# A change to a kernel

A Trainium2 kernel in raw Bass. Each change is traced through the code before it is run; then its result is given, and at the end why.

## The inputs

The reference program's inputs, by name, type and shape:

~~~text
L0_attn_a_x: float32 [4, 1024, 512]
L0_attn_a_Wqkv: float32 [512, 1536]
L0_attn_a_bqkv: float32 [1536]
L0_attn_a_Wo: float32 [512, 512]
L0_attn_a_bo: float32 [512]
L0_attn_b_W_in: float32 [5152, 512]
L0_attn_b_conv_w: float32 [4608, 1, 4]
L0_attn_b_conv_b: float32 [4608]
L0_attn_b_z_bias: float32 [512]
L0_attn_b_D: float32 [32]
L0_attn_b_W_out: float32 [512, 512]
L0_ffn_Wr: float32 [512, 8]
L0_ffn_br: float32 [8]
L0_ffn_Wd: float32 [8, 512, 16]
L0_ffn_bd: float32 [8, 16]
L0_ffn_Wu: float32 [8, 16, 512]
L0_ffn_bu: float32 [8, 512]
~~~

## The kernel

This version passes the check below. Parts that the changes do not touch are left out, as marked.

~~~python
from contextlib import ExitStack
import concourse.bass as bass
from concourse import mybir
F32 = mybir.dt.float32
F32R = mybir.dt.float32r
BF16 = mybir.dt.bfloat16
ALU = mybir.AluOpType
ACT = mybir.ActivationFunctionType
AX = mybir.AxisListType
P = 128
NB = 4
L = 1024
D = 512
TT = L // P
HALF = TT // 2
KT = D // P
HB = 512
HEADS, HS = 16, 32
GROUPS = HEADS * HS // P
SCALE = float(HS) ** -0.5
ORDER = [(0, 0), (0, 3), (0, 2), (0, 1), (1, 0), (1, 7), (1, 6), (1, 5), (1, 4), (1, 1), (1, 2), (1, 3)]
UNITS = len(ORDER)
SCORE_BANK = [2, 4, 2] + [4] * 7 + [2, 4]
BANK_FREE = [-1, 0, 1, 2, 4, 5, 6, 7, 8, 9, 3, 10]
AHEAD = [{2: (0, 1, 2, 3), 3: (4, 5), 4: (6, 7), 5: (8, 9, 10, 11), 6: (12, 13), 7: (14, 15)}] * 2
TURN_AT = 9
MAX_BANK = [0, 1, 2, 3, 0, 2, 0, 2]
MAX_FREE = [-1, -1, 0, 0, 2, 4, 5, 6]
PROJECT_AT = (4, 6, 8, 10)
def span(u):
    c, s = ORDER[u]
    t0 = max(c * HB, s * P)
    return c, s, t0, (c + 1) * HB - t0
NEG = -1.0e30
STACK = 3 * HS
E, R = 8, 16
ER = E * R
ZC = ER + E
BONUS = 3.0 * (1.0 - 1 / 1250)
NH, NS, HD = 32, 64, 16
PAIRS = NH // 2
CONV_TILES = (D + 2 * NH * NS) // P
Z_TILE = CONV_TILES
A_ROW = (CONV_TILES + KT) * P
TAPS = 4
XZ_BANK = [0, 2, 4, 2, 0, 2, 4, 2]
NC = L // P
EPS = 1e-5
WIN = 256
class Signal:
    def __init__(self, sem, per):
        self.sem, self.per = sem, per
    def wait(self, eng, n, k):
        eng.wait_ge(self.sem, n * self.per + (k + 1))
class Chain:
    def __init__(self, eng, sem, per, n):
        self.eng, self.sem, self.per, self.n, self.k = eng, sem, per, n, 0
    def done(self, ins):
        self.k += 1
        ins.then_inc(self.sem, 1)
    def wait(self):
        self.eng.wait_ge(self.sem, self.n * self.per + self.k)
    def link(self, ins):
        self.done(ins)
        self.wait()
    def end(self):
        assert self.k == self.per, (self.sem, self.k, self.per)
def bc(ap, axis, n):
    a = ap.unsqueeze(axis)
    s = list(a.shape)
    s[axis] = n
    return a.broadcast_to(s)
def hybrid_layer(nc, x, Wqkv, bqkv, Wo, bo, W_in, conv_w, conv_b, z_bias, Dskip, W_out,
                 Wr, br, Wd, bd, Wu, bu, out):
    with ExitStack() as ctx:
        def sb(name, shape, dt=F32, at=ctx):
            return at.enter_context(nc.sbuf_tensor(name, shape, dt))
        def sem(name):
            return ctx.enter_context(nc.semaphore(name))
        def signal(name, per):
            return Signal(sem(name), per)
        in_dram = nc.dram_tensor("in_t", (CONV_TILES + KT, P, KT * P), F32, kind="Internal").ap()
        wout_dram = nc.dram_tensor("wout_t", (P, KT * D), F32, kind="Internal").ap()
        X = sb("X", [P, TT, D])
# ... lines 85 to 99 left out
        after = sb("after", [P, P], F32R)
        onesr = sb("onesr", [P, P], F32R)
        ones = sb("ones", [P, P])
        before = sb("before", [P, E, E])
# ... lines 104 to 122 left out
        ps = ctx.enter_context(nc.psum_tensor("ps", [P, 8, HB], F32))
# ... lines 124 to 159 left out
        w_add = signal("w_add", TT)
# ... lines 161 to 182 left out
        g_exp = signal("g_exp", 2)
# ... lines 184 to 187 left out
        u_add = signal("u_add", TT)
        al_pe = signal("al_pe", TT)
        al_dve = signal("al_dve", TT)
# ... lines 191 to 242 left out
        SIGNALS_OF = {
# ... lines 244 to 251 left out
        def start(eng, name):
            for s in SIGNALS_OF[name]:
                eng.sem_inc(s.sem, 1)
        def barrier(eng, b):
            eng.sem_inc(s_tick, 1)
            eng.drain().then_inc(s_bar, 1)
            eng.wait_ge(s_bar, b * 5 + 10)
            eng.sem_inc(s_tick, 1)
        def first_barrier(eng):
            eng.drain().then_inc(s_bar, 1)
            eng.wait_ge(s_bar, 5)
            eng.sem_inc(s_tick, 1)
# ... lines 264 to 271 left out
        with ExitStack() as c:
            V = sb("V", [P, TT, D], at=c)
            VG = sb("VG", [P, TT, P], at=c)
            OT = sb("OT", [P, GROUPS, L], at=c)
# ... lines 276 to 279 left out
            QS = [sb(f"QS{i}", [STACK + 1, 2, L], F32R, at=c) for i in range(2)]
            KS = [sb(f"KS{i}", [STACK + 1, 2, L], F32R, at=c) for i in range(2)]
            EV = [[sb(f"EV{w}{i}", [P, L], F32R, at=c) for i in range(2)] for w in range(2)]
            PR = sb("PR", [P, 2, 2, HB], at=c)
            mneg = sb("mneg", [P, 2, TT], at=c)
            mrow = sb("mrow", [2 * TT, P], F32R, at=c)
            OS = sb("OS", [P, HB], at=c)
# ... lines 287 to 290 left out
            ge_ = sb("ge_", [P, TT, E], at=c)
            gex = sb("gex", [P, TT, E], at=c)
# ... lines 293 to 305 left out
        with ExitStack() as c:
# ... lines 307 to 314 left out
            CD = sb("CD", [P, NC, 2, P], at=c)
# ... lines 316 to 318 left out
            BT = sb("BT", [P, NC, P], at=c)
            LM = sb("LM", [P, 4, HB], at=c)
# ... lines 321 to 323 left out
            XP = sb("XP", [P, NC, 2, 2, HD], at=c)
# ... lines 325 to 331 left out
            SB_ = sb("SB", [P, NC, 2, HD], at=c)
# ... lines 333 to 342 left out
        LOADS = 50
        def stack(eng, hf, which=(0, 1)):
            for hh in range(2):
                j = 2 * hf + hh
                for w in which:
                    for r, part in enumerate(((0, 1, 0), (0, 0, 1))[w]):
                        eng.dma_start((QS, KS)[w][hf][r * HS:(r + 1) * HS, hh, :].bitcast(F32),
                                      EV[w][part][j * HS:(j + 1) * HS, :].bitcast(F32)).then_inc(s_stack[hf][hh], 16)
        @block.sync
        def _(sp):
            def load(dst, src, s=s_load):
                sp.dma_start(dst, src, allow_slow_non_contiguous=True).then_inc(s, 16)
            sp.sem_inc(s_ysave, 64)
            def load_rows(n, par):
                sp.dma_start(rows[:, par, :, :], W_in[bass.ds(n * D, D), :].rearrange("(r p) d -> p r d", p=P)
                             ).then_inc(s_pre_in[par], 16)
# ... lines 359 to 384 left out
            def group_weights(g):
                for w in range(2):
                    sp.dma_start(win_raw[:, 0, w, 1],
                                 Wqkv[:, bass.ds(g * P + w * D, P)].rearrange("(k p) n -> p k n", p=P)).then_inc(s_qkw, 16)
            def first_weights():
                sp.dma_start(wv_raw[:, 1], Wqkv[:, 2 * D:3 * D].rearrange("(k p) n -> p k n", p=P)).then_inc(s_wv, 16)
                group_weights(0)
# ... lines 392 to 402 left out
            with sp.Fori(0, NB) as b:
# ... lines 404 to 410 left out
                def maxima(g, hf):
                    m_act.wait(sp, b * 8 + g * 2 + hf, 1)
                    sp.dma_start(QS[hf][STACK:STACK + 1, :, :].bitcast(F32), mrow[:, :].bitcast(F32)).then_inc(s_mrow[hf], 16)
# ... lines 414 to 431 left out
                def xz_weights(t):
                    r = (0 if t % 2 else Z_TILE) + t // 2
                    sp.dma_start(win_raw[:, t % 2, 0, 1].rearrange("p k n -> p (k n)"), in_dram[r]).then_inc(s_xz[t % 2], 16)
                def pair_weights(j, par, w):
                    sp.dma_start(win_raw[:, par, w, 1].rearrange("p k n -> p (k n)"),
                                 in_dram[bass.ds(j + (KT + w * PAIRS), 1)].rearrange("a p f -> p (a f)")).then_inc(s_bc[par], 16)
# ... lines 438 to 449 left out
                def save_y(j, q):
                    if q == 0:
                        gate.wait(sp, b, m_)
                        sp.sem_inc(s_tick, 1)
                    y_dve.wait(sp, b * PAIRS + j, 1)
                    for c4 in range(4):
                        sp.dma_start(yt[q * 32:(q + 1) * 32, :].rearrange("p (a c l) -> p a c l", a=2, c=4)[:, :, c4, :],
                                     y1[c4 * 32:(c4 + 1) * 32, :, :]).then_inc(s_ysave, 16)
# ... lines 458 to 476 left out
                for t in range(TT):
                    u_add.wait(sp, b * 2 + 1, t + 1)
                    sp.dma_start(out[bass.ds(b, 1), t * P:(t + 1) * P, :].rearrange("a p d -> p (a d)"), X[:, t, :]
                                 ).then_inc(s_out[t], 16)
# ... lines 481 to 485 left out
        def _(pe):
# ... lines 487 to 512 left out
            def three(dst, hi_l, lo_l, hi_r, lo_r, first, last):
                pe.matmul(dst, hi_l, hi_r, start=first, stop=False)
                pe.matmul(dst, hi_l, lo_r, start=False, stop=False)
                return pe.matmul(dst, lo_l, hi_r, start=False, stop=last)
            def turn(n, t):
                ln_xh.wait(pe, n, t + 1)
                if t >= 2:
                    ln_lo.wait(pe, n, t - 1)
                for k in range(KT):
                    i = pe.transpose(ps[:, t % 2, k * P:(k + 1) * P], xh[:, t % 2, k * P:(k + 1) * P], ident[:, :])
                i.then_inc(ln_tp.sem, 1)
            def by_tile(n, product):
                for t in range(TT + 1):
                    if t < TT:
                        turn(n, t)
                    if t >= 1:
                        ln_lo.wait(pe, n, t)
                        product(t - 1, slice((t - 1) * P, t * P))
            def experts(n, f):
                def logits(t, tok):
                    if t >= 2:
                        z_dve.wait(pe, f, t - 1)
                    for k in range(KT):
                        i = three(ps[:, 2 + t % 2, 0:WIN], uh[:, k, tok], ul[:, k, tok],
                                  wdr[:, k, 0:WIN], wdr[:, k, ZC:ZC + WIN], k == 0, k == KT - 1)
                    i.then_inc(z_pe.sem, 1)
                by_tile(n, logits)
                for t in range(TT + 1):
                    if t < TT:
                        if t % HALF == 0:
                            g_w.wait(pe, f, t // HALF + 1)
                        if t >= 2:
                            t_act.wait(pe, f, t - 1)
                        pe.transpose(ps[:, t % 2, 0:P], hg[:, t, :], ident[:, :])
                        pe.transpose(ps[0:3 * E, t % 2, P:2 * P], w3[:, t, :].bitcast(F32), ident[:, :]).then_inc(t_pe.sem, 1)
                    if t >= 1:
                        q = t - 1
                        t_act.wait(pe, f, q + 1)
                        if q >= 4:
                            u_add.wait(pe, f, q - 3)
                        pe.matmul(ps[:, 4 + q % 4, :], hgT[:, q % 2, :], wu[:, :], start=True, stop=False)
                        pe.matmul(ps[:, 4 + q % 4, :], w3T[:, q % 2, :], bu3[:, :], start=False, stop=True).then_inc(u_pe.sem, 1)
            def row_product(product, n, ready_before, ready):
                def part(t, k):
                    return product(ps[:, t % 4, :], k, t * P, k == 0, k == KT - 1)
# ... lines 558 to 564 left out
                for t in range(4, TT):
                    w_add.wait(pe, n, t - 3)
                    for k in range(KT):
                        i = part(t, k)
                    i.then_inc(w_pe.sem, 1)
                w_add.wait(pe, n, TT - 2)
            with pe.Fori(0, NB) as b:
                def values(t, tok):
                    if t == 0:
                        wv_lo.wait(pe, b, 1)
                    if t >= 2:
                        v_done.wait(pe, b, t - 1)
                    for k in range(KT):
                        i = three(ps[:, 2 + t % 2, :], uh[:, k, tok], ul[:, k, tok], wv[:, 0, k, :], wv[:, 1, k, :],
                                  k == 0, k == KT - 1)
                    i.then_inc(v_pe.sem, 1)
                by_tile(b * 4, values)
                def project(g, ch, first=False):
                    w, c = ch // 2, ch % 2
                    if ch == 0:
                        qkw_lo.wait(pe, b * 4 + g, 1)
                    elif not first:
                        pj_lo.wait(pe, b * 4 + g, ch)
                    cols = slice(c * HB, (c + 1) * HB)
                    for k in range(KT):
                        i = three(ps[:, 4 + ch if first else 7, :], win[:, 0, w, 0, k, :], win[:, 0, w, 1, k, :],
                                  uh[:, k, cols], ul[:, k, cols], k == 0, k == KT - 1)
                    i.then_inc(pj.sem, 1)
# ... lines 593 to 609 left out
                def turn_maxima(p):
                    a_max.wait(pe, p, 16)
                    pe.transpose(ps[0:2 * TT, 0, 0:P], mneg[:, :, :].rearrange("p h t -> p (h t)"), ident[:, :]).then_inc(m_pe.sem, 1)
                def scores_b(p, slot, occ, u):
                    c, s, t0, n = span(u)
                    if u == 0:
                        pe.wait_ge(s_mrow[slot], occ * 16 + 16)
                    ex.wait(pe, p, BANK_FREE[u])
                    diag = s * P >= c * HB
                    for hh in range(2):
                        i = pe.matmul(ps[:, SCORE_BANK[u] + hh, 0:n], KS[slot][:, hh, s * P:(s + 1) * P],
                                      QS[slot][:, hh, t0:t0 + n], start=True, stop=not diag)
                        if diag:
                            i = pe.matmul(ps[:, SCORE_BANK[u] + hh, 0:P], identb[:, :], mask_st[:, :], start=False, stop=True)
                    i.then_inc(st_pe.sem, 1)
# ... lines 625 to 671 left out
                row_product(lambda dst, k, t0, first, end:
                            pe.matmul(dst, OT[:, k, t0:t0 + P], wo[:, k, :], start=first, stop=end),
                            b * 2, lambda: o_scaled.wait(pe, b * 8 + 5, 2), lambda: o_scaled.wait(pe, b * 8 + 7, 2))
                experts(b * 4 + 1, b * 2)
                def decay_logits(t, tok):
                    if t >= 2:
                        al_dve.wait(pe, b, t - 1)
                    for k in range(KT):
                        i = three(ps[:, 2 + t % 2, 0:WIN], uh[:, k, tok], ul[:, k, tok],
                                  waw[:, k, 0:WIN], waw[:, k, NH:NH + WIN], k == 0, k == KT - 1)
                    i.then_inc(al_pe.sem, 1)
                by_tile(b * 4 + 2, decay_logits)
                def decays():
                    a_dve.wait(pe, b, 1)
                    for at, lhs in ((0, after), (WIN, onesr)):
                        for part, src in enumerate((ah, al)):
                            i = pe.matmul(ps[:, 6, at:at + NC * NH], lhs[:, :], src[:, :, :].rearrange("p c h -> p (c h)"),
                                          start=(part == 0), stop=(part == 1))
                    i.then_inc(dc_pe.sem, 1)
                def turn_x(t):
                    xz_dve.wait(pe, b, 2 * t + 2)
                    if t >= 1:
                        xt_act.wait(pe, b, t)
                    else:
                        dc_act.wait(pe, b, 1)
                    for c in range(NC):
                        i = pe.transpose(ps[:, 6 + c // 4, (c % 4) * P:(c % 4 + 1) * P],
                                         xT[:, t, c * P:(c + 1) * P], ident[:, :])
                    i.then_inc(xt_pe.sem, 1)
                for t in range(2 * KT):
                    xzw_lo.wait(pe, b, t + 1)
                    if t >= 3 and t != 2:
                        xz_dve.wait(pe, b, t - 1 if t % 2 else t - 3)
                    for c in range(2):
                        for k in range(KT):
                            i = three(ps[:, XZ_BANK[t] + c, :], win[:, t % 2, 0, 0, k, :], win[:, t % 2, 0, 1, k, :],
                                      uh[:, k, c * HB:(c + 1) * HB], ul[:, k, c * HB:(c + 1) * HB], k == 0, k == KT - 1)
                    i.then_inc(xz_pe.sem, 1)
                    if t == 0:
                        decays()
                    elif t % 2 == 0:
                        turn_x(t // 2 - 1)
                def project_half(n, occ, par, w, c, first=False):
                    if w == 0 and c == 0:
                        bcw_lo.wait(pe, n, 1)
                    if c == 0 and not first:
                        bc_dve.wait(pe, n - 1, w + 1)
                    for k in range(KT):
                        i = three(ps[:, 2 * w + c, :], win[:, par, w, 0, k, :], win[:, par, w, 1, k, :],
                                  uh[:, k, c * HB:(c + 1) * HB], ul[:, k, c * HB:(c + 1) * HB],
                                  k == 0, k == KT - 1)
                    if c:
                        i.then_inc(bc_pe.sem, 1)
                def quarter(c):
                    return slice((c % 4) * 32, (c % 4 + 1) * 32), slice((c // 4) * P, (c // 4 + 1) * P)
                def mix(n, par, ahead):
                    def project_ahead(w, c):
                        if ahead is not None:
                            project_half(n + 1, ahead, 1 - par, w, c)
                    def segment(q):
                        seg_pool.wait(pe, n, q + 1)
                        if q == 1:
                            ed_act.wait(pe, n, 1)
                        if q >= 2:
                            seg_act.wait(pe, n, q - 1)
                        for part, src in enumerate((segh, segl)):
                            i = pe.matmul(ps[:, 4 + 3 * (q % 2), :], after[:, :],
                                          src[:, q % 2, :], start=(part == 0), stop=(part == 1))
                        i.then_inc(seg_pe.sem, 1)
                    def inner(q):
                        if q == 0:
                            cd_act.wait(pe, n, 1)
                        if q == 1:
                            dt_act.wait(pe, n, 1)
                        if q >= 2:
                            m_dve.wait(pe, n, q - 1)
                        for c in (2 * q, 2 * q + 1):
                            i = pe.matmul(ps[:, 5 + q % 2, (c % 2) * WIN:(c % 2 + 1) * WIN], Bt[:, par, c * P:(c + 1) * P],
                                          CD[:, c, :, :].rearrange("p h t -> p (h t)"), start=True, stop=True)
                        i.then_inc(g_pe.sem, 1)
# ... lines 752 to 810 left out
                wout_lo.wait(pe, b, 1)
                row_product(lambda dst, k, t0, first, end:
                            three(dst, gh[:, k, t0:t0 + P], gl[:, k, t0:t0 + P], woh[:, k, :], wol[:, k, :], first, end),
                            b * 2 + 1, lambda: gate.wait(pe, b, KT - 1), lambda: gate.wait(pe, b, KT))
                experts(b * 4 + 3, b * 2 + 1)
                barrier(pe, b)
        @block.scalar
        def _(act):
# ... lines 819 to 824 left out
                    for r in range(2):
                        act.wait_ge(s_pre_pe, n * KT + (KT + 1 + r + 1))
                        act.copy(tiles[:, par, r, :], ps[:, par * KT + r, :]).then_inc(s_pre_ca, 1)
            act.wait_ge(s_load, 16 * LOADS)
            act.copy(bu3[:, :], buf[:, :]).then_inc(s_pre_small, 1)
            act.copy(wdr[:, :, 0:ZC], wdf[:, :, :]).then_inc(s_pre_small, 1)
            for k in range(KT):
                act.wait_ge(s_pre_tr, k + 1)
                act.copy(wo[:, k, :], ps[:, k, :]).then_inc(s_pre_act, 1)
            act.wait_ge(s_pre_tr, KT + 1)
            act.copy(waw[:, :, 0:NH], ps[:, 4, 0:KT * NH].rearrange("p (k n) -> p k n", k=KT)).then_inc(s_pre_small, 1)
            first_barrier(act)
            def turn(n):
                for t in range(TT):
                    ln_tp.wait(act, n, t + 1)
                    act.copy(uh[:, :, t * P:(t + 1) * P],
                             ps[:, t % 2, :].rearrange("p (k n) -> p k n", k=KT)).then_inc(ln_hi.sem, 1)
            def experts(n, f):
                turn(n)
                for h in range(2):
                    g_in.wait(act, f, h + 1)
                    act.activation(gex[:, h * HALF:(h + 1) * HALF, :], ge_[:, h * HALF:(h + 1) * HALF, :], ACT.Exp).then_inc(g_exp.sem, 1)
                for t in range(TT):
                    t_pe.wait(act, f, t + 1)
                    if t >= 2:
                        u_pe.wait(act, f, t - 1)
                    act.copy(hgT[:, t % 2, :], ps[:, t % 2, 0:P])
                    act.copy(w3T[:, t % 2, :], ps[0:3 * E, t % 2, P:2 * P]).then_inc(t_act.sem, 1)
            def group_hi(n):
                act.wait_ge(s_qkw, n * 32 + 32)
                act.copy(win[:, 0, :, 0], win_raw[:, 0, :, 1]).then_inc(qkw_hi.sem, 1)
            def wout_split():
                act.wait_ge(s_wout, b * 16 + 16)
                act.copy(woh[:, :, :], wout_raw).then_inc(wout_hi.sem, 1)
            def pair_hi(n, par, occ):
                act.wait_ge(s_bc[par], occ * 32 + 32)
                act.copy(win[:, par, :, 0], win_raw[:, par, :, 1]).then_inc(bcw_hi.sem, 1)
            with act.Fori(0, NB) as b:
# ... lines 863 to 865 left out
                group_hi(b * 4)
                turn(b * 4)
                def project_hi(g, ch, first):
                    w, c = ch // 2, ch % 2
                    if ch == 0 and not first:
                        for i in range(2):
                            for hh in range(2):
                                act.wait_ge(s_stack[i][hh], (b * 4 + g) * 96)
                    pj.wait(act, b * 4 + g, ch + 1)
                    act.sem_inc(s_tick, 1)
                    act.activation(EV[w][0][:, c * HB:(c + 1) * HB], ps[:, 4 + ch if first else 7, :], ACT.Identity,
                                   bias=bqk[:, w * GROUPS:w * GROUPS + 1] if first else
                                   bqk[:, bass.ds(g + w * GROUPS, 1)]).then_inc(pj_hi.sem, 1)
                def maxima(p, prev_slot, prev_occ):
                    m_pe.wait(act, p, 1)
                    if prev_slot is not None:
                        act.wait_ge(s_mrow[prev_slot], prev_occ * 16 + 16)
                    act.copy(mrow[:, :], ps[0:2 * TT, 0, 0:P]).then_inc(m_act.sem, 1)
# ... lines 884 to 888 left out
                for last in (False, True):
                    with (act.Fori(0, GROUPS - 1) if not last else ExitStack()) as i_:
                        g = GROUPS - 1 if last else i_
                        for hf in range(2):
                            p = b * 8 + g * 2 + hf
                            for u in range(UNITS):
                                n = span(u)[3]
                                st_pe.wait(act, p, u + 1)
                                act.activation(PR[:, u % 2, :, 0:n], ps[:, SCORE_BANK[u]:SCORE_BANK[u] + 2, 0:n], ACT.Exp, scale=SCALE).then_inc(ex.sem, 1)
                                if u == TURN_AT and not (last and hf):
                                    maxima(p + 1, hf, b * 4 + g)
# ... lines 900 to 904 left out
                def xz_hi(t):
                    act.wait_ge(s_xz[t % 2], (b * 4 + (t // 2 + 1)) * 16)
                    act.copy(win[:, t % 2, 0, 0], win_raw[:, t % 2, 0, 1]).then_inc(xzw_hi.sem, 1)
                for t in range(2):
                    xz_hi(t)
                turn(b * 4 + 2)
                al_dve.wait(act, b, TT)
                act.activation(a_abs[:, :, :], a_raw[:, :, :], ACT.Abs).then_inc(sp_act.sem, 1)
                sp_act.wait(act, b, 1)
                act.activation(a_abs[:, :, :], a_abs[:, :, :], ACT.Exp, scale=-1.0).then_inc(sp_act.sem, 1)
                sp_act.wait(act, b, 2)
                act.activation(a_abs[:, :, :], a_abs[:, :, :], ACT.Ln, bias=1.0).then_inc(sp_act.sem, 1)
                def wide(bank):
                    return ps[:, bank:bank + 2, :].rearrange("p a c -> p (a c)")
                def tokens_of_x(m):
                    xt_pe.wait(act, b, m + 1)
                    act.copy(Xtok[:, :, m * P:(m + 1) * P],
                             wide(6).rearrange("p (c n) -> p c n", c=NC)).then_inc(xt_act.sem, 1)
                for t in range(2 * KT):
                    m = t // 2
                    xz_pe.wait(act, b, t + 1)
                    if t % 2:
                        act.activation(xT[:, m, :], wide(XZ_BANK[t]), ACT.Identity, scale=conv[:, m, TAPS - 1:TAPS],
                                       bias=conv[:, m, TAPS:TAPS + 1]).then_inc(xz_act.sem, 1)
                    else:
                        if t >= 2:
                            xz_dve.wait(act, b, t - 1)
                        act.activation(etmp, wide(XZ_BANK[t]), ACT.Exp, scale=-1.0, bias=nzb[:, m:m + 1]).then_inc(s_ze, 1)
                        act.wait_ge(s_ze, b * KT + (m + 1))
                        act.activation(etmp, etmp, ACT.Identity, bias=1.0).then_inc(xz_act.sem, 1)
                    if t == 0:
                        dc_pe.wait(act, b, 1)
                        act.activation(dec[:, :, :].rearrange("p c h -> p (c h)"), ps[:, 6, 0:NC * NH], ACT.Exp)
                        act.activation(etot[:, :, :].rearrange("p c h -> p (c h)"), ps[:, 6, WIN:WIN + NC * NH], ACT.Exp).then_inc(dc_act.sem, 1)
                    elif t % 2 == 0:
                        tokens_of_x(m - 1)
                    if t + 2 < 2 * KT:
                        xz_hi(t + 2)
                    elif t % 2 == 0:
                        pair_hi(b * PAIRS, 0, b * 8)
                def tap(n, par, w):
                    if w == 0:
                        cp_pool.wait(act, n, 1)
                    bc_pe.wait(act, n, w + 1)
                    act.activation((Bt, Ct)[w][:, par, :], wide(2 * w), ACT.Identity, scale=cpt[:, par, w, TAPS - 1:TAPS],
                                   bias=cpt[:, par, w, TAPS:TAPS + 1]).then_inc(bc_act.sem, 1)
                def mix(n, par, ahead, later):
# ... lines 952 to 954 left out
                    ed_pe.wait(act, n, 1)
                    act.activation(edec[:, :, :].rearrange("p a t -> p (a t)"), ps[:, 7, 0:2 * P], ACT.Exp).then_inc(ed_act.sem, 1)
                    bc_dve.wait(act, n, 2)
                    for h in range(2):
# ... lines 959 to 965 left out
                    def segment(q):
                        seg_pe.wait(act, n, q + 1)
                        act.activation(LM[:, q, :], ps[:, 4 + 3 * (q % 2), :], ACT.Exp).then_inc(seg_act.sem, 1)
                    segment(0)
                    segment(1)
# ... lines 971 to 997 left out
        def _(dve):
# ... lines 999 to 1017 left out
            first_barrier(dve)
            def tile_stats(n, t):
                dve.bn_stats(stats[:, t, :], X[:, t, :]).then_inc(s_stats, 1)
                if t % HALF == HALF - 1:
                    h = t // HALF
                    dve.wait_ge(s_stats, n * TT + (t + 1))
                    dve.sem_inc(s_tick, 1)
                    for q in range(h * HALF, (h + 1) * HALF):
                        i = dve.bn_aggr(mv[:, q, :], stats[:, q, :])
                    i.then_inc(s_aggr, 1)
                    dve.wait_ge(s_aggr, n * 2 + (h + 1))
                    dve.tensor_scalar(veps[:, h * HALF:(h + 1) * HALF],
                                      mv[:, h * HALF:(h + 1) * HALF, 1:2].rearrange("p t o -> p (t o)"),
                                      EPS, None, ALU.add).then_inc(ln_var.sem, 1)
            def lo(n, t):
                ln_hi.wait(dve, n, t + 1)
                tok = slice(t * P, (t + 1) * P)
                dve.tensor_tensor(ul[:, :, tok], ps[:, t % 2, :].rearrange("p (k n) -> p k n", k=KT),
                                  uh[:, :, tok].bitcast(F32), ALU.subtract).then_inc(ln_lo.sem, 1)
            def center(n, t):
                if t % HALF == 0:
                    ln_rstd.wait(dve, n, t // HALF + 1)
                if t >= 2:
                    ln_tp.wait(dve, n, t - 1)
                dve.tensor_scalar(xh[:, t % 2, :], X[:, t, :], mv[:, t, 0:1], rstd[:, t:t + 1],
                                  ALU.subtract, ALU.mult).then_inc(ln_xh.sem, 1)
            def first_tiles(n):
                for t in range(2):
                    center(n, t)
            def by_tile(n, take):
                for t in range(TT):
                    if 1 <= t < TT - 1:
                        center(n, t + 1)
                    lo(n, t)
                    if t >= 1:
                        take(t - 1)
            def add_tiles(n, product, added, bank, stats_of):
                for t in range(TT):
                    product.wait(dve, n, t + 1)
                    dve.tensor_tensor(X[:, t, :], ps[:, bank + t % 4, :], X[:, t, :], ALU.add).then_inc(added.sem, 1)
                    if stats_of is not None and t >= 1:
                        added.wait(dve, n, t)
                        tile_stats(stats_of, t - 1)
                        if t == HALF + 1:
                            first_tiles(stats_of)
                if stats_of is not None:
                    added.wait(dve, n, TT)
                    tile_stats(stats_of, TT - 1)
            def experts(n, f, stats_of):
                ch = Chain(dve, s_gates, 26, f)
                def logits(t):
                    z_pe.wait(dve, f, t + 1)
                    dve.tensor_tensor(zf[:, t, :], ps[:, 2 + t % 2, 0:ZC], bz[:, :], ALU.add).then_inc(z_dve.sem, 1)
                def gate_weights(h):
                    ts = slice(h * HALF, (h + 1) * HALF)
                    z_dve.wait(dve, f, (h + 1) * HALF)
                    lg = zf[:, ts, ER:ZC]
                    ch.link(dve.tensor_reduce(gmx[:, ts], lg, AX.X, ALU.max))
                    dve.tensor_tensor(ge_[:, ts, :], lg, bc(gmx[:, ts], 2, E), ALU.subtract).then_inc(g_in.sem, 1)
                    g_exp.wait(dve, f, h + 1)
                    ch.link(dve.tensor_reduce(gsum[:, ts], gex[:, ts, :], AX.X, ALU.add))
                    ch.link(dve.reciprocal(gr[:, ts], gsum[:, ts]))
                    ch.link(dve.tensor_tensor(gates[:, ts, :], gex[:, ts, :], bc(gr[:, ts], 2, E), ALU.mult))
                    ch.link(dve.tensor_tensor(gt[:, ts, :, :], bc(gates[:, ts, :], 2, E), bc(gates[:, ts, :], 3, E), ALU.subtract))
                    ch.link(dve.scalar_tensor_tensor(gq[:, ts, :, :], gt[:, ts, :, :], 0.0, bc(before[:, :, :], 1, HALF), ALU.is_ge, ALU.mult))
                    ch.link(dve.scalar_tensor_tensor(gq2[:, ts, :, :], gt[:, ts, :, :], 0.0, gq[:, ts, :, :], ALU.is_gt, ALU.max))
                    ch.link(dve.tensor_reduce(rank[:, ts, :], gq2[:, ts, :, :], AX.X, ALU.add))
                    ch.link(dve.scalar_tensor_tensor(selg[:, ts, :], rank[:, ts, :], 2.0, gates[:, ts, :], ALU.is_lt, ALU.mult))
                    ch.link(dve.tensor_reduce(gsum[:, ts], selg[:, ts, :], AX.X, ALU.add))
                    ch.link(dve.reciprocal(gr[:, ts], gsum[:, ts]))
                    ch.link(dve.tensor_tensor(wexp[:, ts, :], selg[:, ts, :], bc(gr[:, ts], 2, E), ALU.mult))
                    dve.tensor_copy(w3[:, ts, 2 * E:3 * E], wexp[:, ts, :])
                    ch.link(dve.tensor_copy(w3[:, ts, 0:E], wexp[:, ts, :]))
                    dve.tensor_tensor(w3[:, ts, E:2 * E], wexp[:, ts, :], w3[:, ts, 0:E].bitcast(F32), ALU.subtract)
                    for t in range(h * HALF, (h + 1) * HALF):
                        i = dve.scalar_tensor_tensor(hg[:, t, :].rearrange("p (e r) -> p e r", e=E),
                                                     zf[:, t, 0:ER].rearrange("p (e r) -> p e r", e=E), 0.0,
                                                     bc(wexp[:, t, :], 2, R), ALU.max, ALU.mult)
                    i.then_inc(g_w.sem, 1)
                by_tile(n, lambda t: logits(t) if t < TT - 2 else None)
                gate_weights(0)
                logits(TT - 2)
                logits(TT - 1)
                gate_weights(1)
                ch.end()
                add_tiles(f, u_pe, u_add, 4, stats_of)
            def wide(bank):
                return ps[:, bank:bank + 2, :].rearrange("p a c -> p (a c)")
            def pair_lo(n, par):
                bcw_hi.wait(dve, n, 1)
                dve.tensor_tensor(win[:, par, :, 1], win_raw[:, par, :, 1], win[:, par, :, 0].bitcast(F32),
                                  ALU.subtract).then_inc(bcw_lo.sem, 1)
            with dve.Fori(0, NB) as b:
                for par in range(2):
                    dve.wait_ge(s_pre_out[par], 5 * 16)
                def loaded_stats(t):
                    dve.wait_ge(s_x[t], b * 16 + 16)
                    tile_stats(b * 4, t)
                for t in range(HALF + 1):
                    loaded_stats(t)
                def value(t):
                    if t < 2:
                        loaded_stats(t + 6)
                    v_pe.wait(dve, b, t + 1)
                    dve.tensor_tensor(V[:, t, :], ps[:, 2 + t % 2, :], bvb[:, :], ALU.add).then_inc(v_done.sem, 1)
# ... lines 1123 to 1126 left out
                def project_lo(g, ch, first):
                    w, c = ch // 2, ch % 2
                    cols = slice(c * HB, (c + 1) * HB)
                    pj_hi.wait(dve, b * 4 + g, ch + 1)
                    dve.scalar_tensor_tensor(EV[w][1][:, cols], ps[:, 4 + ch if first else 7, :],
                                             bqk[:, w * GROUPS:w * GROUPS + 1] if first else bqk[:, bass.ds(g + w * GROUPS, 1)],
                                             EV[w][0][:, cols].bitcast(F32), ALU.add, ALU.subtract).then_inc(pj_lo.sem, 1)
                def maximum(p, t16):
                    hh, t = t16 // TT, t16 % TT
                    a_pe.wait(dve, p, t16 + 1)
                    b0 = MAX_BANK[t]
                    dve.tensor_reduce(mneg[:, hh, t:t + 1], wide(b0)[:, 0:(t + 1) * P], AX.X, ALU.max, negate=True).then_inc(a_max.sem, 1)
                def take(p, c):
                    pv.wait(dve, p, 4 if c == 0 else 12)
                    o_scaled.wait(dve, p, c)
                    dve.tensor_copy(OS[:, :], ps[:, 6, :]).then_inc(o_copied.sem, 1)
                def invert(p, hf, c, q, parts):
                    if q == 0:
                        o_copied.wait(dve, p, c + 1)
                    cols = slice(q * HB // parts, (q + 1) * HB // parts)
                    i = dve.reciprocal(rec[hf * 64:(hf + 1) * 64, cols], OS[(1 - hf) * 64:(2 - hf) * 64, cols])
                    if q == parts - 1:
                        i.then_inc(o_rec.sem, 1)
# ... lines 1150 to 1153 left out
                for last in (False, True):
                    with (dve.Fori(0, GROUPS - 1) if not last else ExitStack()) as i_:
                        g = GROUPS - 1 if last else i_
                        for hf in range(2):
                            p = b * 8 + g * 2 + hf
                            for u in range(UNITS):
                                if u == 3:
                                    take(p, 0)
                                if not (last and hf):
                                    for t16 in AHEAD[hf].get(u, ()):
                                        maximum(p + 1, t16)
                                if hf == 0 and not last and u in PROJECT_AT:
                                    project_lo(g + 1, PROJECT_AT.index(u), False)
                                if u in (8, 9):
                                    invert(p, hf, 0, u - 8, 2)
                            take(p, 1)
                            invert(p, hf, 1, 0, 1)
                dve.wait_ge(s_bias, b + 1)
                add_tiles(b * 2, w_pe, w_add, 0, b * 4 + 1)
                experts(b * 4 + 1, b * 2, b * 4 + 2)
                def decay_logit(t):
                    al_pe.wait(dve, b, t + 1)
                    dve.tensor_copy(a_raw[:, t, :], ps[:, 2 + t % 2, 0:NH]).then_inc(al_dve.sem, 1)
                by_tile(b * 4 + 2, decay_logit)
                decay_logit(TT - 1)
                sp_act.wait(dve, b, 3)
                dve.tensor_scalar(a_raw[:, :, :], a_raw[:, :, :], 0.0, -1.0, ALU.max, ALU.mult).then_inc(s_ma, 1)
                dve.wait_ge(s_ma, b * 3 + 1)
                dve.tensor_tensor(a_f[:, :, :], a_raw[:, :, :], a_abs[:, :, :], ALU.subtract).then_inc(s_ma, 1)
                dve.wait_ge(s_ma, b * 3 + 2)
                dve.tensor_copy(ah[:, :, :], a_f[:, :, :]).then_inc(s_ma, 1)
                dve.wait_ge(s_ma, b * 3 + 3)
                dve.tensor_tensor(al[:, :, :], a_f[:, :, :], ah[:, :, :].bitcast(F32), ALU.subtract).then_inc(a_dve.sem, 1)
                def taps(dst, src, par_of, ticks, sig):
                    for k in range(1, TAPS):
                        i = dve.scalar_tensor_tensor(dst[:, k:L], src[:, 0:L - k], par_of(TAPS - 1 - k),
                                                     dst[:, k:L], ALU.mult, ALU.add)
                        if k < TAPS - 1:
                            ticks.link(i)
                    i.then_inc(sig.sem, 1)
                ch = Chain(dve, s_xzc, 12, b)
                for t in range(2 * KT):
                    m = t // 2
                    xz_act.wait(dve, b, t + 1)
                    if t % 2:
                        taps(xT[:, m, :], wide(XZ_BANK[t]), lambda k: conv[:, m, k:k + 1], ch, xz_dve)
                    else:
                        ch.link(dve.reciprocal(etmp2, etmp))
# ... lines 1202 to 1204 left out
                def conv_pair(n, par, w):
                    ch = Chain(dve, s_bcc[w], 2, n)
                    bc_act.wait(dve, n, w + 1)
                    taps((Bt, Ct)[w][:, par, :], wide(2 * w), lambda k: cpt[:, par, w, k:k + 1], ch, bc_dve)
                    ch.end()
                def mix(n, par, ahead, later):
                    def masked(q):
                        g_pe.wait(dve, n, q + 1)
                        sel_pool.wait(dve, n, q + 1)
                        dve.tensor_tensor(LM[:, q, :], ps[:, 5 + q % 2, :], LM[:, q, :], ALU.mult).then_inc(m_dve.sem, 1)
# ... lines 1215 to 1239 left out
                def gate_tile(m, n):
                    dve.wait_ge(s_ysave, n * 64 + 128)
                    one = slice(m, m + 1) if isinstance(m, int) else bass.ds(m, 1)
                    def tile(a):
                        return a[:, one, :].rearrange("p a t -> p (a t)")
                    xm, zm = tile(xT), tile(zs)
                    at = (b * KT + m) * 3
                    dve.scalar_tensor_tensor(xm, xm, dsk[:, one], yt, ALU.mult, ALU.add).then_inc(s_gate, 1)
                    dve.wait_ge(s_gate, at + 1)
                    dve.tensor_tensor(zm, xm, zm, ALU.mult).then_inc(s_gate, 1)
                    dve.wait_ge(s_gate, at + 2)
                    dve.sem_inc(s_tick, 1)
                    dve.tensor_copy(tile(gh), zm).then_inc(s_gate, 1)
                    dve.wait_ge(s_gate, at + 3)
                    dve.tensor_tensor(tile(gl), zm, tile(gh).bitcast(F32), ALU.subtract).then_inc(gate.sem, 1)
                for last in (False, True):
                    with (dve.Fori(0, KT - 1) if not last else ExitStack()) as i_:
                        m = KT - 1 if last else i_
                        for q in range(4):
                            n = b * PAIRS + m * 4 + q
                            mix(n, q % 2, not (last and q == 3), not (last and q >= 2))
                            if last and q == 2:
                                wout_hi.wait(dve, b, 1)
                                dve.tensor_tensor(wol, wout_raw, woh[:, :, :].bitcast(F32), ALU.subtract).then_inc(wout_lo.sem, 1)
                        gate_tile(m, b * PAIRS + m * 4 + 3)
                add_tiles(b * 2 + 1, w_pe, w_add, 0, b * 4 + 3)
                experts(b * 4 + 3, b * 2 + 1, None)
                barrier(dve, b)
        @block.gpsimd
        def _(pool):
            start(pool, "gpsimd")
            fills = [(ident, 0.0), (identb, 0.0), (mask_ts, 0.0), (mask_st, 0.0), (tri, 1.0), (ones, 1.0),
                     (afterf, 1.0), (onesr, 1.0), (before, 1.0), (headof, 1.0), (halfs, -0.5)]
            for dst, value in fills:
                a = dst[tuple(slice(None) for _ in dst.shape)]
                if dst is onesr:
                    a = a.bitcast(F32)
                pool.memset(a, value).then_inc(s_mask, 1)
            pool.memset(wdr[:, :, 2 * ZC:].bitcast(F32), 0.0)
            pool.memset(waw[:, :, 2 * NH:].bitcast(F32), 0.0)
            pool.wait_ge(s_mask, len(fills))
            def select(dst, pattern, cm, base, op, fill):
                return pool.affine_select(out=dst, in_=dst, compare_op=op, fill=fill, base=base,
                                          pattern=pattern, channel_multiplier=cm)
# ... lines 1284 to 1302 left out
            def until(sig, n, k):
                sig.wait(pool, n, k)
                pool.sem_inc(s_tick, 1)
            def inverse_roots(n):
                for h in range(2):
                    until(ln_var, n, h + 1)
                    hs = slice(h * HALF, (h + 1) * HALF)
                    pool.tensor_tensor(rstd[:, hs], veps[:, hs], halfs[:, hs], ALU.pow).then_inc(ln_rstd.sem, 1)
            def lo_in_place(hi, lo, raw):
                return pool.tensor_tensor(lo, raw, hi.bitcast(F32), ALU.subtract)
            def group_lo(n):
                until(qkw_hi, n, 1)
                lo_in_place(win[:, 0, :, 0], win[:, 0, :, 1], win_raw[:, 0, :, 1]).then_inc(qkw_lo.sem, 1)
# ... lines 1316 to 1327 left out
                def values(g, hf):
                    at = g * P + hf * 64
                    pool.tensor_copy(VG[:, :, hf * 64:(hf + 1) * 64],
                                     V[:, :, at:at + 64] if isinstance(g, int) else V[:, :, bass.ds(at, 64)]
                                     ).then_inc(vg_done.sem, 1)
# ... lines 1333 to 1370 left out
                def taps_of(n, j, par):
                    pool.tensor_copy(cpt[:, par, 0, :], conv[:, bass.ds(j + KT, 1), :].rearrange("p a k -> p (a k)"))
                    pool.tensor_copy(cpt[:, par, 1, :], conv[:, bass.ds(j + KT + PAIRS, 1), :].rearrange("p a k -> p (a k)")
                                     ).then_inc(cp_pool.sem, 1)
# ... lines 1375 to 1380 left out
                    def segment(q):
                        if q >= 2:
                            until(seg_pe, n, q - 1)
                        for k, (dst, src) in enumerate(((segh, ah), (segl, al))):
                            i = pool.tensor_tensor(dst[:, q % 2, :].rearrange("p (c h t) -> p c h t", c=2, h=2),
                                                   bc(src[:, 2 * q:2 * q + 2, two].bitcast(F32), 3, P),
                                                   bc(bc(tri[:, :], 1, 2), 1, 2), ALU.mult)
                        i.then_inc(seg_pool.sem, 1)
                    def keep(q):
                        until(seg_act, n, q + 1)
                        v = LM[:, q, :].rearrange("p (c t) -> p c t", t=P)
                        pool.affine_select(out=v, in_=v, compare_op=ALU.is_ge, fill=0.0, base=0,
                                           pattern=[[0, 4], [1, P]], channel_multiplier=-1).then_inc(sel_pool.sem, 1)
# ... lines 1394 to 1425 left out
_INS = ["L0_attn_a_x", "L0_attn_a_Wqkv", "L0_attn_a_bqkv", "L0_attn_a_Wo", "L0_attn_a_bo", "L0_attn_b_W_in",
        "L0_attn_b_conv_w", "L0_attn_b_conv_b", "L0_attn_b_z_bias", "L0_attn_b_D", "L0_attn_b_W_out",
        "L0_ffn_Wr", "L0_ffn_br", "L0_ffn_Wd", "L0_ffn_bd", "L0_ffn_Wu", "L0_ffn_bu"]
def kernel(**inputs):
# ... lines 1430 to 1435 left out
    for name in _INS:
        a = _np.ascontiguousarray(inputs[name])
        arrays[f"in_{name}_dram"] = a
        args.append(nc.dram_tensor(f"in_{name}_dram", a.shape, _mybir.dt.from_np(a.dtype), kind="ExternalInput").ap())
    out = nc.dram_tensor("out_dram", (NB, L, D), _mybir.dt.float32, kind="ExternalOutput").ap()
# ... lines 1441 to 1444 left out
~~~

## The check

Each version is built for the chip and then run in the instruction-level simulator with its race detector on. The run must end, and the outputs must be finite and agree with the reference within bounds. A version can fail by a data race, a semaphore race, a deadlock, NaN or inf, wrong values, a read of memory that it has not written, or a refusal by the build. The simulator fills memory that was never written with NaN and refuses most reads of bytes that still belong to an earlier tile.

## Change 1, to the kernel above

~~~diff
--- before.py
+++ after.py
@@ -12,6 +12,7 @@
 L = 1024
 D = 512
 TT = L // P
+GATES_AT = 3
 HALF = TT // 2
 KT = D // P
 HB = 512
@@ -707,9 +708,9 @@
                             i = three(ps[:, XZ_BANK[t] + c, :], win[:, t % 2, 0, 0, k, :], win[:, t % 2, 0, 1, k, :],
                                       uh[:, k, c * HB:(c + 1) * HB], ul[:, k, c * HB:(c + 1) * HB], k == 0, k == KT - 1)
                     i.then_inc(xz_pe.sem, 1)
-                    if t == 0:
+                    if t == 1:
                         decays()
-                    elif t % 2 == 0:
+                    elif t >= 2 and t % 2 == 0:
                         turn_x(t // 2 - 1)
                 def project_half(n, occ, par, w, c, first=False):
                     if w == 0 and c == 0:
@@ -932,11 +933,11 @@
                         act.activation(etmp, wide(XZ_BANK[t]), ACT.Exp, scale=-1.0, bias=nzb[:, m:m + 1]).then_inc(s_ze, 1)
                         act.wait_ge(s_ze, b * KT + (m + 1))
                         act.activation(etmp, etmp, ACT.Identity, bias=1.0).then_inc(xz_act.sem, 1)
-                    if t == 0:
+                    if t == 1:
                         dc_pe.wait(act, b, 1)
                         act.activation(dec[:, :, :].rearrange("p c h -> p (c h)"), ps[:, 6, 0:NC * NH], ACT.Exp)
                         act.activation(etot[:, :, :].rearrange("p c h -> p (c h)"), ps[:, 6, WIN:WIN + NC * NH], ACT.Exp).then_inc(dc_act.sem, 1)
-                    elif t % 2 == 0:
+                    elif t >= 2 and t % 2 == 0:
                         tokens_of_x(m - 1)
                     if t + 2 < 2 * KT:
                         xz_hi(t + 2)
@@ -1044,11 +1045,14 @@
             def first_tiles(n):
                 for t in range(2):
                     center(n, t)
-            def by_tile(n, take):
+            def by_tile(n, take, last_added=None):
                 for t in range(TT):
                     if 1 <= t < TT - 1:
                         center(n, t + 1)
                     lo(n, t)
+                    if t == 0 and last_added is not None:
+                        last_added()
+                        tile_stats(n, TT - 1)
                     if t >= 1:
                         take(t - 1)
             def add_tiles(n, product, added, bank, stats_of):
@@ -1060,10 +1064,7 @@
                         tile_stats(stats_of, t - 1)
                         if t == HALF + 1:
                             first_tiles(stats_of)
-                if stats_of is not None:
-                    added.wait(dve, n, TT)
-                    tile_stats(stats_of, TT - 1)
-            def experts(n, f, stats_of):
+            def experts(n, f, stats_of, last_added):
                 ch = Chain(dve, s_gates, 26, f)
                 def logits(t):
                     z_pe.wait(dve, f, t + 1)
@@ -1094,8 +1095,14 @@
                                                      zf[:, t, 0:ER].rearrange("p (e r) -> p e r", e=E), 0.0,
                                                      bc(wexp[:, t, :], 2, R), ALU.max, ALU.mult)
                     i.then_inc(g_w.sem, 1)
-                by_tile(n, lambda t: logits(t) if t < TT - 2 else None)
-                gate_weights(0)
+                def take(t):
+                    if t < TT - 2:
+                        logits(t)
+                    if t == GATES_AT:
+                        gate_weights(0)
+                by_tile(n, take, last_added)
+                if GATES_AT is None:
+                    gate_weights(0)
                 logits(TT - 2)
                 logits(TT - 1)
                 gate_weights(1)
@@ -1170,11 +1177,11 @@
                             invert(p, hf, 1, 0, 1)
                 dve.wait_ge(s_bias, b + 1)
                 add_tiles(b * 2, w_pe, w_add, 0, b * 4 + 1)
-                experts(b * 4 + 1, b * 2, b * 4 + 2)
+                experts(b * 4 + 1, b * 2, b * 4 + 2, lambda: w_add.wait(dve, b * 2, TT))
                 def decay_logit(t):
                     al_pe.wait(dve, b, t + 1)
                     dve.tensor_copy(a_raw[:, t, :], ps[:, 2 + t % 2, 0:NH]).then_inc(al_dve.sem, 1)
-                by_tile(b * 4 + 2, decay_logit)
+                by_tile(b * 4 + 2, decay_logit, lambda: u_add.wait(dve, b * 2, TT))
                 decay_logit(TT - 1)
                 sp_act.wait(dve, b, 3)
                 dve.tensor_scalar(a_raw[:, :, :], a_raw[:, :, :], 0.0, -1.0, ALU.max, ALU.mult).then_inc(s_ma, 1)
@@ -1263,7 +1270,7 @@
                                 dve.tensor_tensor(wol, wout_raw, woh[:, :, :].bitcast(F32), ALU.subtract).then_inc(wout_lo.sem, 1)
                         gate_tile(m, b * PAIRS + m * 4 + 3)
                 add_tiles(b * 2 + 1, w_pe, w_add, 0, b * 4 + 3)
-                experts(b * 4 + 3, b * 2 + 1, None)
+                experts(b * 4 + 3, b * 2 + 1, None, lambda: w_add.wait(dve, b * 2 + 1, TT))
                 barrier(dve, b)
         @block.gpsimd
         def _(pool):
~~~

### Trace

1. The diff, in order.
   - New constant `GATES_AT = 3`.
   - PE xz loop: `decays()` (PSUM bank 6, `a_dve`, `dc_pe`) moves from t = 0 to t = 1. The `turn_x` guard becomes `t >= 2 and t % 2 == 0`.
   - ACT xz loop: the `dec`/`etot` exponentials (bank 6, `dc_act`) move the same way, and so does the `tokens_of_x` guard.
   - DVE `by_tile` gains `last_added`. After `lo(n, 0)` it calls that and then `tile_stats(n, TT - 1)` (`X`, `stats`, `mv`, `veps`, `s_stats`, `s_aggr`, `ln_var`).
   - `add_tiles` loses its closing `added.wait(dve, n, TT)` and `tile_stats`.
   - `experts` takes `last_added`. `gate_weights(0)` (`g_in`, `g_exp`, `s_gates`, `g_w`) moves from after `by_tile` into `take` at t = 3.
   - Three call sites pass lambdas waiting on `w_add` or `u_add`.

2. Decays on PE and ACT. Does moving both to t = 1 leave a circular wait?
   - PE t = 0: product of xz tile 0, nothing after it. PE t = 1: product into banks 2 and 3, then `a_dve.wait`, then bank 6.
   - ACT t = 0: the z activations, then `xz_hi(2)`. ACT t = 1: `xz_pe` count 2, activation of `xT`, `dc_pe.wait`, the two Exps, then `xz_hi(3)`.
   - PE t = 2 needs `xzw_lo` count 3, whose high half ACT made at t = 0. After its product, `turn_x(0)` waits `dc_act.wait(pe, b, 1)`, which ACT posts at t = 1.
   - PE t = 3 needs `xzw_lo` count 4, fed by `xz_hi(3)`, issued after `dc_pe`. PE increments that before its t = 2.
   - `a_dve` is posted by DVE before its own xz loop, after `sp_act` count 3, which ACT posts before its loop.
   - With t = 1 odd, the even branches still run at 2, 4 and 6. The order holds, and bank 6 is written by `turn_x` only after the `dc_act` wait.

3. The delayed statistics. The removed block held `added.wait(dve, n, TT)` and the statistics of tile 7. Who now orders them?
   - After experts' `add_tiles` and after the attention `add_tiles`, the next `by_tile` gets the matching lambda: `w_add` b*2 for n = b*4+1, `u_add` b*2 for n = b*4+2, `w_add` b*2+1 for n = b*4+3. These are the n values given as `stats_of`. The last `experts` gives `stats_of` None, so no statistics are owed.
   - `w_add.wait(dve, b * 2, TT)` comes before `bn_stats` of X[:, 7], so the read of X follows completion of the add.
   - Inside `tile_stats`, t = 7 waits `s_stats` at n*8+8. Tiles 0 to 6 give 7 and this one the eighth.
   - `center(n, 4)` is called in `by_tile` at t = 3 and waits `ln_rstd` count 2. `ln_var` count 2 is posted at t = 0, and Pool answers it.
   - `lo(n, 0)` now runs before these statistics. It needs `ln_hi` 1, hence `ln_tp` 1, hence `ln_xh` 1, which `first_tiles` posts inside `add_tiles` at t = 5. Nothing there needs tile 7.

4. PSUM banks with the closing wait gone. Can PE write bank 2 or 3 while DVE still reads the row products there?
   - The w adds read `bank + t % 4` with bank 0, so tile 6 is bank 2 and tile 7 bank 3. `row_product` ends at `w_add` count 6, covering banks 0 and 1 for `turn`.
   - The first logits go to bank 2 after `ln_lo.wait(pe, n, 1)`. `lo(n, 0)` is issued on DVE after the add of tile 7.
   - The Trainium skill's PSUM page says the VectorE queue is strict FIFO, and the vector engine page says the next op does not start until the pipe empties unless it is not held. The add of tile 6 is covered outright by `added.wait(dve, n, 7)`. For tile 7, bank 3 is written only after `ln_lo` count 2; `lo(n, 1)` follows `last_added()`, an explicit wait for add 7. Bank 3 is therefore covered by a semaphore.
   - For u products the banks are 4 to 7, which the decay logits do not touch.

5. The early `gate_weights(0)`, counts first.
   - There are thirteen `ch.link` calls per half, so two halves give 26, as `Chain(dve, s_gates, 26, f)` expects.
   - The call happens in `by_tile` at t = 4: `center(n, 5)`, `lo(n, 4)`, `take(3)`, which is `logits(3)` then `gate_weights(0)`. `z_dve.wait(dve, f, 4)` is met by logits 0 to 3.

6. Can `g_exp.wait(dve, f, h + 1)` be met at that point?
   - DVE has by now issued centers 0 and 1 (`first_tiles`), 2 (t = 1), 3, 4 and 5 (t = 4). `ln_xh` stands at six for this n. `center(n, 6)` belongs to t = 5 and `center(n, 7)` to t = 6, both behind the wait.
   - `g_exp` is incremented by `act.activation(gex[...], ..., ACT.Exp).then_inc(g_exp.sem, 1)` in ACT's `experts`. Its first line is `turn(n)`, and the diff leaves it so.
   - That `turn` loops t = 0 to 7 with `ln_tp.wait(act, n, t + 1)` before each copy. At t = 6 it needs `ln_tp` count 7.
   - PE posts count 7 in `turn(n, 6)`, which begins with `ln_xh.wait(pe, n, 7)`. Only `center(n, 6)` posts that.
   - So DVE waits for ACT's Exp, ACT for PE's seventh transpose, PE for DVE's `center(n, 6)`. The cycle closes.

7. Could a spare count open it?
   - `Signal.wait` asks for n*per + k + 1; the leading one matches the single `sem_inc` per signal in `start`. The first half at f = 0 asks for `g_exp` 2, which takes that one plus one Exp.
   - `ln_xh` and `ln_tp` have the same form. `SIGNALS_OF` is left out, but one start count gives no slack.
   - ACT runs in program order, and the Exp loop stands after the complete `turn(n)`. In the older order all eight centers preceded the Exp wait, so the moved call alone makes the cycle.

8. Ranking. The moves of steps 2 to 4 hold on the printed lines. The cycle of step 6 needs no particular timing: it is met in the first `experts` call of batch 0, n = 1, f = 0, on every schedule. The forecast is a hang with DVE at `g_exp`, ACT at `ln_tp` count 7 and PE at `ln_xh` count 7.

Verdict before the run: it deadlocks (chance of passing: 2 in 100).

### Result

The version deadlocked.

~~~text
DeadlockException: Deadlock detected!
simulate(): machine quiescent with 7 timeline(s) still parked — deadlock:
  Core 0: PE waits for DVE, DVE waits for ACT, ACT waits for PE.
  The program has branches, so an instruction said to be still to come may never run.
  Core 0: PE is stuck at I-2246 (EventSemaphore, just before kernel.py:523): ln_xh (Sem145) is 15 and must be >= 16. DVE I-4933 (TensorScalarPtr, kernel.py:1043) adds 1 on each pass of its loop, and DVE is stuck in that loop at I-5595; 31 more instructions would add to it.
  Core 0: DVE is stuck at I-5595 (TensorReduce, kernel.py:1079): g_exp (Sem179) is 1 and must be >= 2. ACT I-4305 (Activation, kernel.py:847) would add 1, but comes 4 instructions after I-4293, where ACT is stuck; 3 more instructions would add to it.
  Core 0: ACT is stuck at I-4293 (TensorCopy, kernel.py:841): ln_tp (Sem146) is 15 and must be >= 16. PE I-772 (Matmult, kernel.py:523) adds 1 on each pass of its loop, and PE is stuck in that loop at I-2246; 31 more instructions would add to it.
  Core 0: SP is stuck at I-362 (DMACopy, kernel.py:435): xz_pe (Sem195) is 1 and must be >= 2. PE I-2563 (Matmult, kernel.py:517) would add 1, but comes 262 instructions after I-2246, where PE is stuck; 7 more instructions would add to it.
  Core 0: PL is stuck at I-7107 (EventSemaphore, just before kernel.py:1317): ln_var (Sem143) is 5 and must be >= 6. DVE I-4927 (TensorScalarPtr, kernel.py:1030) adds 1 on each pass of its loop, and DVE is stuck in that loop at I-5595; 7 more instructions would add to it.
~~~

## Trying a fix

Step 6 found it: DVE needs `g_exp` 2, ACT `ln_tp` 16 and PE `ln_xh` 16, all n = 1. ACT's first Exp must enter its `turn`. Another lost ordering: `decays()` moved past PE's t = 1 product, whose banks 2 and 3 now need `al_dve` count 8.

~~~diff
--- before.py
+++ after.py
@@ -702,4 +702,6 @@
                 for t in range(2 * KT):
                     xzw_lo.wait(pe, b, t + 1)
+                    if t == 1:
+                        al_dve.wait(pe, b, TT)
                     if t >= 3 and t != 2:
                         xz_dve.wait(pe, b, t - 1 if t % 2 else t - 3)
@@ -836,14 +838,18 @@
             act.copy(waw[:, :, 0:NH], ps[:, 4, 0:KT * NH].rearrange("p (k n) -> p k n", k=KT)).then_inc(s_pre_small, 1)
             first_barrier(act)
-            def turn(n):
+            def turn(n, gate_half=None):
                 for t in range(TT):
                     ln_tp.wait(act, n, t + 1)
                     act.copy(uh[:, :, t * P:(t + 1) * P],
                              ps[:, t % 2, :].rearrange("p (k n) -> p k n", k=KT)).then_inc(ln_hi.sem, 1)
+                    if gate_half is not None and t == GATES_AT + 1:
+                        gate_half(0)
             def experts(n, f):
-                turn(n)
-                for h in range(2):
+                def gate_half(h):
                     g_in.wait(act, f, h + 1)
                     act.activation(gex[:, h * HALF:(h + 1) * HALF, :], ge_[:, h * HALF:(h + 1) * HALF, :], ACT.Exp).then_inc(g_exp.sem, 1)
+                turn(n, None if GATES_AT is None else gate_half)
+                for h in range(0 if GATES_AT is None else 1, 2):
+                    gate_half(h)
                 for t in range(TT):
                     t_pe.wait(act, f, t + 1)
~~~

ACT's copy t = 4 gives `lo(n, 4)` its `ln_hi`; DVE then posts `g_in` with logits 0 to 3 complete, so Exp 0 can run and centers 6 and 7 follow. `g_exp` still gets two increments per call. Waiting for `al_dve` 8 keeps the xz product off banks 2 and 3 until decay logits 6 and 7 are read, while `decays()` stays at t = 1. The remaining risk is an ordering resting on left-out lines. Chance of passing: 86 in 100.

The patched version passed the check.

The pass confirms both hunks together; no run tested the `al_dve` wait alone, and the patched version was not run on a chip. The Exp hunk cures the cycle and keeps the early call, but ACT's copies 5 to 7 now follow `g_in`. "all n = 1" is wrong for `g_exp`, indexed by f = 0. "must enter its `turn`" is too strong: `GATES_AT = 5` would call after `center(n, 7)` (not run).

## Why change 1 failed

Each engine's stream halts at an unmet wait; that rule decides the case, and the messages show DVE, ACT and PE each halted at one. The kernel before the change called `gate_weights(0)` after `by_tile`, when all eight centers had been issued.

The rule for the lost ordering is that a PE write to a PSUM bank must be ordered after the DVE reads of the values it overwrites. That the change lost this ordering is read from the code, since no run reported a race there. Before, `a_dve.wait` in `decays()` at t = 0 stood between the last decay logits and the t = 1 product.

The skill's overview gives each engine its own stream, synchronized only through semaphores, so a chip would hang too.

The trace in hindsight. The forecast of a deadlock was right. Step 6 decided it, and the run settles step 7's doubt over the left-out `SIGNALS_OF`: one start count gives no slack.

Step 2's "The order holds" is right about circular waits, the question it asked. Step 8's "The moves of steps 2 to 4 hold on the printed lines" goes further and overlooks banks 2 and 3: before the t = 1 product PE had waited only for `al_dve` count 6, while `decay_logit` 6 and 7 read those banks. A bank race is likely. No run showed it, because the deadlock came first, and left-out Pool lines could bear on `xzw_lo`. The patched version orders it with `al_dve.wait(pe, b, TT)`.

To carry over. When a block with a cross-engine wait moves earlier into a loop, list what that engine has not yet issued and check whether the awaited engine needs it first. When a block moves later, also check what its waits protected in between, PSUM banks included.
